# Two cross-attention layers, each followed by routed expert feed-forward blocks

A Trainium2 kernel in raw Bass, and a series of changes to it. Each change is traced through the code, then its result is given.

The kernel runs four phases, A to D: cross-attention, an expert pass, a masked cross-attention and a second expert pass, over NG = 8 groups of TG = 4 tiles of 128 rows. In each phase PE, ACT and DVE, and in A to C Pool as well, run their own instruction streams through `pipeline(..., step)`, where `step(a, m, t)` works on an entering, a middle and a trailing group, each one behind the last. The residual stream x_all stays in SBUF, products go through eight PSUM banks that several stages share, and most working buffers have two slots, chosen by group parity or by expert index. Only semaphores order the engines against each other: a stage posts one with then_inc, and its readers wait for a count, mostly one that `Group.at` computes from the group number.

## The inputs

The reference program's inputs, by name, type and shape:

~~~text
x: float32 [32, 128, 128]
ctx_1024: float32 [32, 77, 128]
mask_SxS2_bk1: bool [128, 77]
g_xattn: float32 [2]
g_ffn: float32 [2]
L0_xattn_w_q: float32 [128, 128]
L0_xattn_w_k: float32 [128, 128]
L0_xattn_w_v: float32 [128, 128]
L0_ffn_Wg: float32 [128, 8]
L0_ffn_W1: float32 [8, 128, 256]
L0_ffn_b1: float32 [8, 256]
L0_ffn_W2: float32 [8, 256, 128]
L0_ffn_b2: float32 [8, 128]
L1_xattn_wq: float32 [128, 128]
L1_xattn_bq: float32 [128]
L1_xattn_wk: float32 [128, 128]
L1_xattn_bk: float32 [128]
L1_xattn_wv: float32 [128, 128]
L1_xattn_bv: float32 [128]
L1_xattn_wo: float32 [128, 128]
L1_xattn_bo: float32 [128]
L1_ffn_W_gate_router: float32 [128, 8]
L1_ffn_expert_bias: float32 [8]
L1_ffn_Wg: float32 [8, 128, 96]
L1_ffn_Wu: float32 [8, 128, 96]
L1_ffn_Wd: float32 [8, 96, 128]
L1_ffn_Wg_s: float32 [128, 96]
L1_ffn_Wu_s: float32 [128, 96]
L1_ffn_Wd_s: float32 [96, 128]
~~~

## The kernel

This version passes the check below. Parts that the changes do not touch are left out, as marked.

~~~python
from contextlib import ExitStack
import concourse.bass as bass
from concourse import mybir
F32 = mybir.dt.float32
F32R = mybir.dt.float32r
BF16 = mybir.dt.bfloat16
F16 = mybir.dt.float16
U8 = mybir.dt.uint8
ALU = mybir.AluOpType
ACT = mybir.ActivationFunctionType
AX = mybir.AxisListType
P = 128
D = 128
NB = 32
TG = 4
NG = NB // TG
GT = TG * P
S2 = 77
SK = 78
GK = TG * SK
E = 8
HC = 2
F1 = 96
FC = 7
NH = 16
DH = 8
HQ = 4
NC4 = NH // HQ
VW = 10
EPS = 1e-5
EPS_ROUTE = 1e-20
MASK_FILL = -998244352.0
TAKEN = -3.0e38
HALF_RANGE = 10.397207708399179
class Group:
    def __init__(self, i, c):
        self.i, self.c, self.parity = i, c, c % 2
    def at(self, n, k):
        return n * self.c + k if self.i is None else self.i * (2 * n) + (n * self.c + k)
# ... lines 40 to 68 left out
WIDTH = dict(wg0=P, b2=P, sel0=E * P, w1=E * HC * P, w2=E * HC * P, wq=NC4 * P, wg1=P, sel1=FC * P,
             wgu=2 * FC * P, wd=FC * P)
WCOL, NW = {}, 0
# ... lines 72 to 74 left out
WPIECE = NW // NG
assert WPIECE * NG == NW and WCOL["wg0"][1] <= WPIECE
def flamingo_kernel(nc, x, ctxT, mask, gates, ident_in, part_in, rank_in, weights, wq0, wk0, wv0T,
# ... lines 78 to 80 left out
    def sb(name, shape, dt=F32):
        return scope[0].enter_context(nc.sbuf_tensor(name, shape, dt))
# ... lines 83 to 86 left out
    def sem(name):
        return ctx.enter_context(nc.semaphore(name))
    with ctx:
        psum = ctx.enter_context(nc.psum_tensor("psum", [P, 8, 512], F32))
# ... lines 91 to 122 left out
        wk1 = sb("wk1", [P, NC4 * P])
        bq1 = sb("bq1", [P, NC4])
        bk1 = sb("bk1", [P, NC4])
        wv1 = sb("wv1", [P, P])
        bv1 = sb("bv1", [S2, P])
        wo1 = sb("wo1", [P, P])
        bo1 = sb("bo1", [1, P])
        ones_row = sb("ones_row", [1, P])
        eb1 = sb("eb1", [P, E])
        mask_u8 = sb("mask_u8", [P, SK], U8)
        mask_f = sb("mask_f", [P, SK])
        mask_bf = sb("mask_bf", [P, SK], BF16)
        some_key = sb("some_key", [P, 1])
        exp_scale = sb("exp_scale", [P, 1])
        ctxg = sb("ctxg", [P, 2, GK])
        stats = sb("stats", [P, 2, TG, 6])
# ... lines 139 to 180 left out
        class LayerNorm:
# ... lines 182 to 191 left out
            def dve_stats(self, v, g):
# ... lines 193 to 195 left out
                for t in range(TG):
                    ins = v.bn_stats(st[:, p, t, :], x_all[:, g.tile(t), :])
# ... lines 198 to 208 left out
            def dve_norm(self, v, g):
# ... lines 210 to 212 left out
                for t in range(TG):
                    ins = v.tensor_scalar(xo[:, p, t, :], x_all[:, g.tile(t), :], m[:, p, t, 0:1],
                                          rs[:, p, t:t + 1], ALU.subtract, ALU.mult)
                ins.then_inc(self.xn_ready, 1)
            def pe_transpose(self, pe, g):
                xo = self.bufs[4]
                pe.wait_ge(self.xn_ready, g.at(1, 1))
                for t in range(TG):
                    ins = pe.transpose(self.bank[:, t * P:(t + 1) * P], xo[:, g.parity, t, :], ident[:])
                ins.then_inc(self.t_ready, 1)
            def act_high(self, a, g):
                a.wait_ge(self.t_ready, g.at(1, 1))
                if self.split:
                    o = xh[:, g.cols(1), :]
                    a.activation(o, self.bank.rearrange("p (a c) -> p a c", a=1), ACT.Copy).then_inc(self.hi_done, 1)
                else:
                    a.activation(self.dst[:, g.parity, :], self.bank, ACT.Copy).then_inc(self.hi_done, 1)
            def dve_low(self, v, g):
                v.wait_ge(self.hi_done, g.at(1, 1))
                v.tensor_tensor(xl[:, g.cols(1), :], self.bank.rearrange("p (a c) -> p a c", a=1),
                                xh[:, g.cols(1), :].bitcast(F32), ALU.subtract).then_inc(self.lo_done, 1)
        class RouterLogits:
            def __init__(self, name, ln, wh, wl, lt_bank, lg_bank):
# ... lines 236 to 240 left out
            def pe_product(self, pe, g):
                pe.wait_ge(self.ln.lo_done, g.at(1, 1))
                h, l = xh[:, g.cols(1), :], xl[:, g.cols(1), :]
                o = self.lt_bank.rearrange("p (a c) -> p a c", a=1)
# ... lines 245 to 247 left out
            def act_copy(self, a, g):
                a.wait_ge(self.lt_ready, g.at(1, 1))
                a.activation(lt_s[:, g.parity, :], self.lt_bank, ACT.Copy).then_inc(self.lt_copied, 1)
            def pe_transpose(self, pe, g):
                pe.wait_ge(self.lt_copied, g.at(1, 1))
                for t in range(TG):
                    ins = pe.transpose(self.lg_bank[:, t * P:(t + 1) * P],
                                       lt_s[:, g.parity, t * P:(t + 1) * P], ident[:])
                ins.then_inc(self.lg_ready, 1)
            def dve_copy(self, v, g):
                v.wait_ge(self.lg_ready, g.at(1, 1))
                v.tensor_copy(logits[:, g.tiles(), :],
                              self.lg_bank.rearrange("p (t e) -> p t e", t=TG)[:, :, 0:E]).then_inc(self.lg_copied, 1)
        def product3(pe, o, wh, wl, h, l, start=True, stop=True):
            pe.matmul(o, wh, h, start=start, stop=False)
# ... lines 263 to 276 left out
        def dve_setup(v):
            k = [0]
            def link(ins):
                k[0] += 1
                ins.then_inc(s_dvec, 1)
                v.wait_ge(s_dvec, k[0])
            v.memset(bias_hr[:], HALF_RANGE)
            v.memset(zero_col[:], 0.0)
            link(v.memset(ones_row[:], 1.0))
            v.wait_ge(s_small, 16 * len(small))
            v.tensor_copy(ident_bf[:], ident[:])
            link(v.tensor_copy(mask_f[:], mask_u8[:]))
            v.tensor_scalar(mask_bf[:], mask_f[:], MASK_FILL, None, ALU.mult)
            link(v.tensor_reduce(some_key[:], mask_f[:, 0:S2], AX.X, ALU.min))
            link(v.tensor_scalar(exp_scale[:], some_key[:], -float(DH) ** -0.5, float(DH) ** -0.5, ALU.mult, ALU.add))
            v.tensor_scalar(bqlo[:], bq1[:], part[:, 0:1], None, ALU.mult)
            v.tensor_scalar(bklo[:], bk1[:], part[:, 1:2], None, ALU.mult).then_inc(s_dve_setup, 1)
        dve_parts.append(dve_setup)
# ... lines 295 to 321 left out
        A = with_a
# ... lines 323 to 334 left out
        def sp_a(sp):
            for g in range(NG):
                if g >= 2:
                    sp.wait_ge(a_v_ready, g - 1)
                sp.dma_start(ctxg[:, g % 2, :], ctxT[:, g * GK:(g + 1) * GK]).then_inc(a_ctx[g % 2], 16)
                if g >= 2:
                    sp.wait_ge(s_split, g - 1)
# ... lines 342 to 344 left out
            def step(a, m, t):
                if t:
                    ln1.pool_rstd(q, t)
                if a:
                    ln0.pool_rstd(q, a)
                    pool_split(q, a)
            pipeline(q, step)
        pool_parts.append(pool_a)
        def pe_a(pe):
            def step(a, m, t):
                if m:
                    p = m.parity
                    pe.wait_ge(ln0.hi_done, m.at(1, 1))
                    pe.wait_ge(a_k_done, m.at(1, 1))
                    if not (m.i is None and m.c == 0):
                        pe.wait_ge(a_sub, m.at(1, 0))
                    for b in range(TG):
                        ins = pe.matmul(bank[3][:, b * SK:(b + 1) * SK], A["xt"][:, p, b * P:(b + 1) * P],
                                        A["k0"][:, p, b * SK:(b + 1) * SK], start=True, stop=True)
                    ins.then_inc(a_s_ready, 1)
                if a:
                    p = a.parity
                    first = a.i is None and a.c == 0
                    pe.wait_ge(a_ctx[p], a.pair(16, 16))
                    if not first:
                        pe.wait_ge(a_k_done, a.at(1, 0))
                        pe.wait_ge(a_v_done, a.at(1, 0))
                        pe.wait_ge(ln0.hi_done, a.at(1, 0))
                    pe.matmul(bank[1][:, 0:GK], w_m0[:], ctxg[:, p, :], start=True, stop=True).then_inc(a_k_ready, 1)
                    for b in range(TG):
                        ins = pe.matmul(bank[2][0:S2, b * P:(b + 1) * P], ctxg[:, p, b * SK:b * SK + S2],
                                        w_wv0[:], start=True, stop=True)
                    ins.then_inc(a_v_ready, 1)
                    ln0.pe_transpose(pe, a)
                if m:
                    p = m.parity
                    pe.wait_ge(a_exp, m.at(1, 1))
                    if not (m.i is None and m.c == 0):
                        pe.wait_ge(a_pt_done, m.at(1, 0))
                    for b in range(TG):
                        ins = pe.transpose(bank[4][0:S2, b * P:(b + 1) * P], A["pr"][:, p, b, :], ident[:])
                    ins.then_inc(a_pt_ready, 1)
                if t:
                    if not (t.i is None and t.c == 0):
                        pe.wait_ge(lg0.lg_copied, t.at(1, 0))
                    ln1.pe_transpose(pe, t)
                if m:
                    p = m.parity
                    pe.wait_ge(a_pt_done, m.at(1, 1))
                    pe.wait_ge(a_v_done, m.at(1, 1))
                    if not (m.i is None and m.c == 0):
                        pe.wait_ge(a_res, m.at(1, 0))
                    for b in range(TG):
                        ins = pe.matmul(bank[5][:, b * P:(b + 1) * P], A["pt"][:, p, b * P:(b + 1) * P],
                                        A["v0"][:, p, b * P:(b + 1) * P], start=True, stop=True)
                    ins.then_inc(a_o_ready, 1)
                if t:
                    if not (t.i is None and t.c == 0):
                        pe.wait_ge(lg0.lt_copied, t.at(1, 0))
                    pe.wait_ge(s_split, t.at(1, 1))
                    lg0.pe_product(pe, t)
                    lg0.pe_transpose(pe, t)
            pipeline(pe, step)
        pe_parts.append(pe_a)
        def act_a(a_):
            def step(a, m, t):
                if a:
                    p = a.parity
                    a_.wait_ge(a_k_ready, a.at(1, 1))
                    a_.activation(A["k0"][:, p, :], bank[1][:, 0:GK], ACT.Copy).then_inc(a_k_done, 1)
                    a_.wait_ge(a_v_ready, a.at(1, 1))
                    a_.activation(A["v0"][:, p, :], bank[2][0:S2, :], ACT.Copy).then_inc(a_v_done, 1)
                    ln0.act_high(a_, a)
                if m:
                    p = m.parity
                    a_.wait_ge(a_sub, m.at(1, 1))
                    a_.activation(A["pr"][:, p, :, :], A["sm"][:, p, :, :], ACT.Exp,
                                  bias=zero_col[:, 0:1], scale=float(D) ** -0.5).then_inc(a_exp, 1)
                    a_.wait_ge(a_pt_ready, m.at(1, 1))
                    a_.activation(A["pt"][:, p, :], bank[4][0:S2, :], ACT.Copy).then_inc(a_pt_done, 1)
                if t:
                    ln1.act_high(a_, t)
                    lg0.act_copy(a_, t)
            pipeline(a_, step)
        act_parts.append(act_a)
        def dve_a(v):
# ... lines 431 to 433 left out
            def step(a, m, t):
                if t:
                    p = t.parity
                    v.wait_ge(a_o_ready, t.at(1, 1))
                    for b in range(TG):
                        ins = v.scalar_tensor_tensor(
                            out=x_all[:, t.tile(b), :], in0=bank[5][:, b * P:(b + 1) * P].rearrange("p (a c) -> p a c", a=1),
                            scalar=A["rg"][:, p, b:b + 1], in1=x_all[:, t.tile(b), :], op0=ALU.mult, op1=ALU.add)
                    ins.then_inc(a_res, 1)
                    wait_apart(v, a_res, t.at(1, 1))
                    ln1.dve_stats(v, t)
                if m:
                    p = m.parity
                    v.wait_ge(a_s_ready, m.at(1, 1))
                    s = bank[3][:, 0:GK].rearrange("p (b k) -> p b k", b=TG)[:, :, 0:S2]
                    link = Link(v, a_ch1, m, 1)
                    link(v.tensor_reduce(A["mx"][:, p, :], s, AX.X, ALU.max))
                    v.tensor_tensor(A["sm"][:, p, :, :], s,
                                    A["mx"][:, p, :].unsqueeze(2).broadcast_to([P, TG, S2]), ALU.subtract).then_inc(a_sub, 1)
                if a:
                    ln0.dve_stats(v, a)
                if t:
                    ln1.dve_norm(v, t)
                if a:
                    if not (a.i is None and a.c < 2):
                        v.wait_ge(ln0.t_ready, a.at(1, -1))
                    ln0.dve_norm(v, a)
                if m:
                    p = m.parity
                    v.wait_ge(a_exp, m.at(1, 1))
                    link = Link(v, a_ch2, m, 2)
                    link(v.tensor_reduce(A["rs"][:, p, :], A["pr"][:, p, :, :], AX.X, ALU.add))
                    link(v.reciprocal(A["ri"][:, p, :], A["rs"][:, p, :]))
                    v.tensor_scalar(A["rg"][:, p, :], A["ri"][:, p, :], tg[:, 0:1], None, ALU.mult).then_inc(a_rg, 1)
                    v.wait_ge(a_rg, m.at(1, 1))
                if t:
                    ln1.dve_low(v, t)
                    lg0.dve_copy(v, t)
# ... lines 472 to 477 left out
            def link(ins):
                k[0] += 1
                ins.then_inc(s_rchain, 1)
                v.wait_ge(s_rchain, k[0])
# ... lines 482 to 527 left out
        def dve_route0(v):
            v.wait_ge(lg0.lg_copied, NG)
            links_used[0] = dve_route(v, 0, 0, 0, rt_b, r1)
        dve_parts.append(dve_route0)
# ... lines 532 to 535 left out
        B = dict(hr=sb("b_hr", [P, 2, HC, GT]), hs=sb("b_hs", [P, 2, HC, GT]),
                 hh=sb("b_hh", [P, 2, HC, GT], F32R), hl=sb("b_hl", [P, 2, HC, GT], F32R),
                 y=sb("b_y", [P, 2, GT]))
        class ExpertPass:
            def __init__(self, name, n, y):
# ... lines 541 to 553 left out
                self.yt_ready = sem(f"{name}_y_transposed")
                self.res = sem(f"{name}_residual_done")
            def first(self, g):
                return g.i is None and g.c == 0
            def before(self, eng, s, g, k, back):
                if g.i is None and self.n * g.c + k - back < 0:
                    return
                eng.wait_ge(s, g.at(self.n, k - back + 1))
            def prev(self, m, t, k):
                return (m, k - 1) if k else (t, self.n - 1)
            def dve_place(self, v, a):
                p = a.parity
                if not (a.i is None and a.c < 2):
                    v.wait_ge(self.st_ready, a.at(1, -1))
                v.tensor_copy(ss[:, p, :, 0:E], sc_h[:, a.tiles(), :].bitcast(F32))
                v.tensor_copy(ss[:, p, :, 32:32 + E], sc_l[:, a.tiles(), :].bitcast(F32)).then_inc(self.ss_ready, 1)
            def pe_place(self, pe, a, misc):
                pe.wait_ge(self.ss_ready, a.at(1, 1))
                for b in range(TG):
                    ins = pe.transpose(misc[:, b * P:(b + 1) * P], ss[:, a.parity, b, :], ident[:])
                ins.then_inc(self.st_ready, 1)
            def act_place(self, a_, a, misc):
                a_.wait_ge(self.st_ready, a.at(1, 1))
                a_.activation(st[:, a.parity, :], misc, ACT.Copy).then_inc(self.st_done, 1)
            def act_high(self, a_, g, k):
                self.before(a_, self.scaled, g, k, 0)
                self.before(a_, self.used, g, k, 2)
                q = (self.n * g.c + k) % 2
                a_.activation(*self.high(q), ACT.Copy).then_inc(self.hi_done, 1)
            def dve_low(self, v, g, k):
                self.before(v, self.hi_done, g, k, 0)
                q = (self.n * g.c + k) % 2
                o, i0, i1 = self.low(q)
                v.tensor_tensor(o, i0, i1, ALU.subtract).then_inc(self.lo_done, 1)
            def act_y(self, a_, t, ybank):
                a_.wait_ge(self.used, t.at(self.n, self.n))
                a_.activation(self.y[:, t.parity, :], ybank, ACT.Copy).then_inc(self.y_done, 1)
            def pe_y(self, pe, t, misc):
                pe.wait_ge(self.y_done, t.at(1, 1))
                for b in range(TG):
                    ins = pe.transpose(misc[:, b * P:(b + 1) * P], self.y[:, t.parity, b * P:(b + 1) * P], ident[:])
                ins.then_inc(self.yt_ready, 1)
            def dve_residual(self, v, t, misc):
                v.wait_ge(self.yt_ready, t.at(1, 1))
                xt = x_all[:, t.tiles(), :]
                v.tensor_tensor(xt, misc.rearrange("p (b c) -> p b c", b=TG), xt, ALU.add).then_inc(self.res, 1)
                wait_apart(v, self.res, t.at(1, 1))
        Z, SBC, Y, MISC = [bank[0:2], bank[2:4]], [bank[4], bank[5]], bank[6], bank[7]
        xb = ExpertPass("b", E, B["y"])
# ... lines 603 to 608 left out
        def pe_b(pe):
            pe.wait_ge(s_split, NG)
            pe.wait_ge(ln1.lo_done, NG)
            def up(g, e):
                q = e % 2
                h, l = xh[:, g.cols(1), :], xl[:, g.cols(1), :]
                xb.before(pe, xb.z_read, g, e, 2)
                for c in range(HC):
                    o = Z[q][c].rearrange("p (a c) -> p a c", a=1)
                    ins = product3(pe, o, w1s(w1h, e, c), w1s(w1l, e, c), h, l)
                ins.then_inc(xb.z_ready, 1)
                if e == 0:
                    pe.wait_ge(xb.st_done, g.at(1, 1))
                xb.before(pe, xb.scaled, g, e, 2)
                pe.matmul(SBC[q], sel0[:, e, :], st[:, g.parity, :], start=True, stop=True).then_inc(xb.bc_ready, 1)
            def down(g, e):
                q = e % 2
                if e == 0:
                    if not xb.first(g):
                        pe.wait_ge(xb.y_done, g.at(1, 0))
                    pe.matmul(Y, b2h, st[:, g.parity, :], start=True, stop=False)
                    pe.matmul(Y, b2l, st[:, g.parity, :], start=False, stop=False)
                xb.before(pe, xb.lo_done, g, e, 0)
                for c in range(HC):
                    ins = product3(pe, Y, w1s(w2h, e, c), w1s(w2l, e, c), Bb["hh"][:, q, c, :], Bb["hl"][:, q, c, :],
                                   start=False, stop=(e == E - 1 and c == HC - 1))
                ins.then_inc(xb.used, 1)
            def place(a):
                if not (a.i is None and a.c < 3):
                    pe.wait_ge(ln2.lo_done, a.at(1, -2))
                xb.pe_place(pe, a, MISC)
            def y_back(a, t):
                if a:
                    pe.wait_ge(xb.st_done, a.at(1, 1))
                elif not xb.first(t):
                    pe.wait_ge(ln2.lo_done, t.at(1, 0))
                xb.pe_y(pe, t, MISC)
            def step(a, m, t):
                if m:
                    up(m, 0)
                if t:
                    down(t, E - 1)
                if m:
                    for e in range(1, E):
                        up(m, e)
                        down(m, e - 1)
                        if e == 1 and a:
                            place(a)
                        if e == 3 and t:
                            y_back(a, t)
                        if e == 6 and t:
                            ln2.pe_transpose(pe, t)
                else:
                    if a:
                        place(a)
                    if t:
                        y_back(a, t)
                        ln2.pe_transpose(pe, t)
            pipeline(pe, step)
        pe_parts.append(pe_b)
        def act_b(a_):
# ... lines 670 to 673 left out
                for c in range(HC):
                    ins = a_.activation(Bb["hr"][:, q, c, :], Z[q][c], ACT.Relu, bias=b1s[:, e, c:c + 1])
                ins.then_inc(xb.z_read, 1)
            def step(a, m, t):
                if m:
                    for e in range(E):
                        relu(m, e)
                        g, k = xb.prev(m, t, e)
                        if g:
                            xb.act_high(a_, g, k)
                        if e == 1 and t:
                            xb.act_y(a_, t, Y)
                        if e == 2 and a:
                            xb.act_place(a_, a, MISC)
                        if e == 7 and t:
                            ln2.act_high(a_, t)
                else:
                    if t:
                        xb.act_high(a_, t, E - 1)
                        xb.act_y(a_, t, Y)
                    if a:
                        xb.act_place(a_, a, MISC)
                    if t:
                        ln2.act_high(a_, t)
            pipeline(a_, step)
        act_parts.append(act_b)
        def dve_b(v):
            v.memset(ss[:], 0.0).then_inc(xb.ss_chain, 1)
            v.wait_ge(xb.ss_chain, 1)
            def scale(g, e):
                q = e % 2
                xb.before(v, xb.z_read, g, e, 0)
                xb.before(v, xb.bc_ready, g, e, 0)
                xb.before(v, xb.hi_done, g, e, 2)
                v.tensor_tensor(Bb["hs"][:, q, :, :], Bb["hr"][:, q, :, :],
                                SBC[q].unsqueeze(1).broadcast_to([P, HC, GT]), ALU.mult).then_inc(xb.scaled, 1)
            def low(g, k):
                xb.before(v, xb.used, g, k, 2)
                xb.dve_low(v, g, k)
            def step(a, m, t):
                if m:
                    for e in range(E):
                        scale(m, e)
                        g, k = xb.prev(m, t, e)
                        if g:
                            low(g, k)
                        if e == 0 and a:
                            xb.dve_place(v, a)
                        if e == 4 and t:
                            xb.dve_residual(v, t, MISC)
                            ln2.dve_stats(v, t)
                        if e == 5 and t:
                            ln2.dve_norm(v, t)
                        if e == 7 and t:
                            ln2.dve_low(v, t)
                else:
                    if a:
                        xb.dve_place(v, a)
                    if t:
                        low(t, E - 1)
                        xb.dve_residual(v, t, MISC)
                        ln2.dve_stats(v, t)
                        ln2.dve_norm(v, t)
                        ln2.dve_low(v, t)
# ... lines 738 to 740 left out
            def step(a, m, t):
                if t:
                    ln2.pool_rstd(q, t)
# ... lines 744 to 746 left out
        NU = 9
        NQ = TG * NC4
        NHALF = NQ // 2
# ... lines 750 to 777 left out
        MU = [bank[5], bank[7]]
        ln3 = LayerNorm("c_ln", M1, (stats, mv, vpe, rstd, xn))
        lg1 = RouterLogits("c_router", ln3, wg1h, wg1l, M1, M1)
        def before(eng, s, n, g, k, back=0, wait=None):
            if g.i is None and n * g.c + k - back < 0:
                return
            if wait:
                wait(eng, s, g.at(n, k - back + 1))
            else:
                eng.wait_ge(s, g.at(n, k - back + 1))
        def lagged(m, t, k):
            return (m, k) if k >= 0 else (t, NQ + k)
        def sp_c(sp):
            for g in range(NG):
                if g < 2:
                    sp.wait_ge(a_v_ready, NG)
                else:
                    sp.wait_ge(u_ready, NU * (g - 1))
                sp.dma_start(ctxg[:, g % 2, :], ctxT[:, g * GK:(g + 1) * GK]).then_inc(c_ctx[g % 2], 16)
        sp_parts.append(sp_c)
        def pe_c(pe):
# ... lines 799 to 816 left out
            def scores(m, h):
# ... lines 818 to 821 left out
                if h % 2 == 0:
                    pe.wait_ge(kb_ready, m.at(TG, b + 1))
                for k in range(2):
                    c = (h % 2) * 2 + k
# ... lines 826 to 830 left out
            def transpose(g, q):
                h = q // 2
                before(pe, s1_exp, NHALF, g, h)
                before(pe, lo_done, NQ, g, q, 2)
                for j in range(HQ):
                    ins = pe.transpose(bank[2 + q % 2][0:S2, j * P:(j + 1) * P],
                                       pf1[:, h % 2, (q % 2) * HQ + j, :], ident[:])
                ins.then_inc(t1_ready, 1)
            def values(g, q):
                b, c = q // NC4, q % NC4
                before(pe, lo_done, NQ, g, q)
                if c == 0:
                    before(pe, o_read, TG, g, b, 1)
                    if b == 0:
                        pe.wait_ge(v_split, g.at(1, 1))
                for j in range(HQ):
                    h = c * HQ + j
                    o = bank[4][:, h * 3 * VW:(h + 1) * 3 * VW]
                    vv = v3[:, g.parity, b, h, :, :].rearrange("p s d -> p (s d)")
                    pe.matmul(o, ph[:, q % 2, j * P:(j + 1) * P], vv, start=True, stop=False)
                    ins = pe.matmul(o, pl_[:, q % 2, j * P:(j + 1) * P], vv, start=False, stop=True)
                ins.then_inc(pv_used, 1)
            def turn_out(t):
                pe.wait_ge(o_done, t.at(TG, TG))
                if not (t.i is None and t.c == 0):
                    pe.wait_ge(lg1.lg_copied, t.at(1, 0))
                for b in range(TG):
                    ins = pe.transpose(M1[:, b * P:(b + 1) * P], on[:, t.parity, b, :], ident[:])
                ins.then_inc(ot_ready, 1)
            def project(t):
                pe.wait_ge(ot_done, t.at(1, 1))
                for b in range(TG):
# ... lines 863 to 866 left out
            def step(a, m, t):
                for i in range(NQ):
                    if m and i % 2 == 0:
                        scores(m, i // 2)
                    g, q = lagged(m, t, i - 3)
                    if g:
                        transpose(g, q)
                    g, q = lagged(m, t, i - 5)
                    if g:
                        values(g, q)
                    if a and 0 <= i - 5 < NU:
                        prepare(a, i - 5)
                    if t and i == 7:
                        turn_out(t)
                    if t and i == 9:
                        project(t)
                    if t and i == 12:
                        ln3.pe_transpose(pe, t)
                    if t and i == 13:
                        lg1.pe_product(pe, t)
                    if t and i == 15:
                        lg1.pe_transpose(pe, t)
            pe.wait_ge(ln2.lo_done, NG)
            pipeline(pe, step)
        pe_parts.append(pe_c)
        def act_c(a_):
# ... lines 893 to 899 left out
            def high(g, q):
                before(a_, t1_ready, NQ, g, q)
                before(a_, pv_used, NQ, g, q, 2)
                a_.activation(ph[:, q % 2, :], bank[2 + q % 2][0:S2, :], ACT.Copy).then_inc(hi_done, 1)
            def exp(m, h):
                before(a_, s1_sub, NHALF, m, h)
# ... lines 906 to 908 left out
            def step(a, m, t):
                for i in range(NQ):
                    g, q = lagged(m, t, i - 3)
                    if g:
                        high(g, q)
                    if m and i % 2 == 1:
                        exp(m, i // 2)
                    if a and 0 <= i - 5 < NU - 1:
                        prepare(a, i - 5)
                    if t and i == 8:
                        a_.wait_ge(ot_ready, t.at(1, 1))
                        a_.activation(ot[:, t.parity, :], M1, ACT.Copy).then_inc(ot_done, 1)
                    if t and i == 12:
                        ln3.act_high(a_, t)
                    if t and i == 14:
                        lg1.act_copy(a_, t)
            pipeline(a_, step)
        act_parts.append(act_c)
        def dve_c(v):
# ... lines 928 to 955 left out
            def low(g, q):
                before(v, hi_done, NQ, g, q)
                before(v, pv_used, NQ, g, q, 2)
                v.tensor_tensor(pl_[:, q % 2, :], bank[2 + q % 2][0:S2, :], ph[:, q % 2, :], ALU.subtract).then_inc(lo_done, 1)
            def combine(g, b):
                before(v, pv_used, NQ, g, NC4 * b + NC4 - 1)
# ... lines 962 to 974 left out
            def step(a, m, t):
                for i in range(NQ):
                    if m and i % 2 == 0:
                        shift(m, i // 2)
                    g, q = lagged(m, t, i - 3)
                    if g:
                        low(g, q)
                    if i % NC4 == 0:
                        g, q = lagged(m, t, i - 8)
                        if g:
                            combine(g, q // NC4)
                    if a and 0 <= i - 6 < NU:
                        prepare(a, i - 6)
                    if t and i == 10:
                        residual(t)
                        ln3.dve_stats(v, t)
                    if t and i == 11:
                        ln3.dve_norm(v, t)
                    if t and i == 13:
                        ln3.dve_low(v, t)
                    if t and i == 15:
                        lg1.dve_copy(v, t)
            pipeline(v, step)
        dve_parts.append(dve_c)
        def pool_c(q_):
            q_.wait_ge(ln2.lo_done, NG)
            q_.memset(kb[:].bitcast(F32), 0.0).then_inc(kb_zero, 1)
            q_.memset(v3[:], 0.0).then_inc(kb_zero, 1)
            q_.wait_ge(kb_zero, 2)
            q_.memset(v3[:, :, :, :, 0, DH:DH + 1], 1.0).then_inc(kb_zero, 1)
            q_.wait_ge(kb_zero, 3)
            def split_values(a):
                before(q_, u_read, NU, a, NU - 1)
                p = a.parity
                link = Link(q_, v_chain, a, 4)
                def heads(t):
                    return t[:].rearrange("p (b h d) -> p b h d", b=TG, h=NH)
                def split(s):
                    return v3[:, p, :, :, s, 0:DH]
                before(q_, pv_used, NQ, a, NQ - 1, 2 * NQ, wait_apart)
                link(q_.tensor_copy(split(0), heads(vf)))
                link(q_.tensor_tensor(heads(vr), heads(vf), split(0), ALU.subtract), wait_apart)
                link(q_.tensor_copy(split(1), heads(vr)))
                link(q_.tensor_tensor(heads(vr2), heads(vr), split(1), ALU.subtract), wait_apart)
                q_.tensor_copy(split(2), heads(vr2)).then_inc(v_split, 1)
                q_.wait_ge(v_split, a.at(1, 1))
            def place_keys(m, b):
                before(q_, u_read, NU, m, 2 * NC4 - 1)
                before(q_, s1_ready, NHALF, m, 2 * b + 1, 4, wait_apart)
                for j in range(HQ):
                    r = slice(4 * DH * j, 4 * DH * (j + 1))
                    ins = q_.tensor_copy(kb[r, b % 2, :, j, :], ks[r, m.parity, :, b, :])
                ins.then_inc(kb_ready, 1)
                q_.wait_ge(kb_ready, m.at(TG, b + 1))
            def step(a, m, t):
                if m:
                    place_keys(m, 0)
                    place_keys(m, 1)
                    place_keys(m, 2)
                    place_keys(m, 3)
                if t:
                    ln3.pool_rstd(q_, t)
                if a:
                    split_values(a)
            pipeline(q_, step)
        pool_parts.append(pool_c)
        new_scope()
        rt = {n: sb(f"r1_{n}_all", [P, NB, E]) for n in ("val", "pick", "tmp", "first", "second", "sig", "wt")}
        B = dict(hr=sb("d_hr", [P, 2, HC, GT]), hs=sb("d_hs", [P, 2, 1, GT]),
                 hh=sb("d_hh", [P, 2, 1, GT], F32R), hl=sb("d_hl", [P, 2, 1, GT], F32R),
# ... lines 1045 to 1050 left out
        def act_route1(a):
            a.wait_ge(lg1.lg_copied, NG)
            a.activation(rt["wt"][:], logits[:], ACT.Exp, bias=zero_col[:, 0:1], scale=-1.0).then_inc(s_re, 1)
        act_parts.append(act_route1)
# ... lines 1055 to 1059 left out
        def pe_d(pe):
            pe.wait_ge(ln3.lo_done, NG)
            def up(g, e):
                q = (FC * g.c + e) % 2
                h, l = xh[:, g.cols(1), :], xl[:, g.cols(1), :]
                xd.before(pe, d_mul, g, e, 2)
                for k in range(2):
                    o = Z[q][k].rearrange("p (a c) -> p a c", a=1)
                    ins = product3(pe, o, gus(wguh, k, e), gus(wgul, k, e), h, l)
                ins.then_inc(xd.z_ready, 1)
                if e == 0:
                    pe.wait_ge(xd.st_done, g.at(1, 1))
                xd.before(pe, xd.scaled, g, e, 2)
                pe.matmul(SBC[q], sel1[:, e, :], st[:, g.parity, :], start=True, stop=True).then_inc(xd.bc_ready, 1)
            def down(g, e):
                q = (FC * g.c + e) % 2
                if e == 0 and not xd.first(g):
                    pe.wait_ge(xd.y_done, g.at(1, 0))
                xd.before(pe, xd.lo_done, g, e, 0)
                product3(pe, Y, wdh[:, e * P:(e + 1) * P], wdl[:, e * P:(e + 1) * P], B["hh"][:, q, 0, :],
                         B["hl"][:, q, 0, :], start=(e == 0), stop=(e == FC - 1)).then_inc(xd.used, 1)
            def place(a):
                if not (a.i is None and a.c < 3):
                    pe.wait_ge(xd.res, a.at(1, -2))
                xd.pe_place(pe, a, MISC)
            def y_back(a, t):
                if a:
                    pe.wait_ge(xd.st_done, a.at(1, 1))
                elif not xd.first(t):
                    pe.wait_ge(xd.res, t.at(1, 0))
                xd.pe_y(pe, t, MISC)
            def step(a, m, t):
                if m:
                    up(m, 0)
                if t:
                    down(t, FC - 1)
                if m:
                    for e in range(1, FC):
                        up(m, e)
                        down(m, e - 1)
                        if e == 1 and a:
                            place(a)
                        if e == 4 and t:
                            y_back(a, t)
                else:
                    if a:
                        place(a)
                    if t:
                        y_back(a, t)
            pipeline(pe, step)
        pe_parts.append(pe_d)
        def act_d(a_):
            def silu(g, e):
                q = (FC * g.c + e) % 2
                xd.before(a_, xd.z_ready, g, e, 0)
                xd.before(a_, d_mul, g, e, 2)
                a_.activation(sg[:, q, 0, :], Z[q][0], ACT.Silu).then_inc(d_silu, 1)
            def step(a, m, t):
                if m:
                    for e in range(FC):
                        silu(m, e)
                        g, k = xd.prev(m, t, e)
                        if g:
                            xd.act_high(a_, g, k)
                        if e == 1 and t:
                            xd.act_y(a_, t, Y)
                        if e == 2 and a:
                            xd.act_place(a_, a, MISC)
                else:
                    if t:
                        xd.act_high(a_, t, FC - 1)
                        xd.act_y(a_, t, Y)
                    if a:
                        xd.act_place(a_, a, MISC)
            pipeline(a_, step)
        act_parts.append(act_d)
        def dve_d(v):
# ... lines 1137 to 1144 left out
            def mul(g, e):
                q = (FC * g.c + e) % 2
                xd.before(v, d_silu, g, e, 0)
                v.tensor_tensor(sg[:, q, 1, :], sg[:, q, 0, :], Z[q][1], ALU.mult).then_inc(d_mul, 1)
            def scale(g, e):
                q = (FC * g.c + e) % 2
                xd.before(v, d_mul, g, e, 0)
                xd.before(v, xd.bc_ready, g, e, 0)
                xd.before(v, xd.hi_done, g, e, 2)
                v.tensor_tensor(B["hs"][:, q, 0, :], sg[:, q, 1, :], SBC[q], ALU.mult).then_inc(xd.scaled, 1)
            def low(g, k):
                xd.before(v, xd.used, g, k, 2)
                xd.dve_low(v, g, k)
            def step(a, m, t):
                if m:
                    for e in range(FC):
                        mul(m, e)
                        g, k = xd.prev(m, t, e)
                        if g:
                            low(g, k)
                        scale(m, e)
                        if e == 0 and a:
                            xd.dve_place(v, a)
                        if e == 5 and t:
                            xd.dve_residual(v, t, MISC)
                else:
                    if a:
                        xd.dve_place(v, a)
                    if t:
                        low(t, FC - 1)
                        xd.dve_residual(v, t, MISC)
            pipeline(v, step)
        dve_parts.append(dve_d)
        def sp_d(sp):
            ov = out.rearrange("b p d -> p b d")
            with sp.Fori(0, NG // 2) as i:
                for c in range(2):
                    g = Group(i, c)
                    sp.wait_ge(xd.res, g.at(1, 1))
                    sp.dma_start(ov[:, g.tiles(), :], x_all[:, g.tiles(), :]).then_inc(s_out[c], 16)
            for c in range(2):
# ... lines 1186 to 1208 left out
_OUT_SHAPE = (NB, P, D)
def kernel(**inputs):
    import numpy as np
    import concourse.bacc as bacc
    from concourse.bass_utils import run_bass_kernel_spmd
    a = {k: np.asarray(v) for k, v in inputs.items()}
    z = lambda *shape: np.zeros(shape, np.float32)
    ctxT = z(D, NB, SK)
    ctxT[:, :, :S2] = a["ctx_1024"].transpose(2, 0, 1)
    mask = np.ones((P, SK), np.uint8)
    mask[:, :S2] = a["mask_SxS2_bk1"].view(np.uint8)
    gates = np.broadcast_to(np.concatenate([a["g_xattn"], a["g_ffn"]])[None, :], (P, 4))
    def stack(w):
        o = np.zeros(w.shape[:-1] + (NC4, HQ, 4, DH), np.float32)
        o[..., 0:3, :] = w.reshape(w.shape[:-1] + (NC4, HQ, 1, DH))
        return o.reshape(w.shape[:-1] + (NC4 * P,))
    def columns(v):
        return stack(v).reshape(NC4, P).T
    def side_by_side(w):
        n = -(-w.shape[0] // P)
# ... lines 1229 to 1255 left out
    for r in range(FC * P):
        e = r // F1
        if e <= E:
            sel1[[e, 32 + e], r // P, r % P] = 1.0
    part["sel0"], part["sel1"] = sel0.reshape(P, -1), sel1.reshape(P, -1)
    lows = z(P, 2)
    rows = np.arange(P) % (4 * DH) // DH
    lows[rows == 2, 0] = 1.0
    lows[rows == 1, 1] = 1.0
    rank = np.broadcast_to(np.arange(E, 0, -1).astype(np.float32)[None, :], (P, E))
    arrays = dict(
        x=a["x"], ctxT=ctxT.reshape(D, -1), mask=mask, gates=gates, ident_in=np.eye(P, dtype=np.float32),
        part_in=lows, rank_in=rank, weights=np.concatenate([part[n] for n in WIDTH], 1),
        wq0=a["L0_xattn_w_q"], wk0=a["L0_xattn_w_k"], wv0T=a["L0_xattn_w_v"].T,
        b1=a["L0_ffn_b1"].reshape(E, HC, P).transpose(2, 0, 1),
        bqs=columns(a["L1_xattn_bq"]), wks=stack(a["L1_xattn_wk"].T), bks=columns(a["L1_xattn_bk"]),
        wvT=a["L1_xattn_wv"].T, bv=np.broadcast_to(a["L1_xattn_bv"][None, :], (S2, D)),
        woT=a["L1_xattn_wo"].T, bo=a["L1_xattn_bo"][None, :],
        ebias=np.broadcast_to(a["L1_ffn_expert_bias"][None, :], (P, E)))
    nc = bacc.Bacc("TRN2", target_bir_lowering=False, num_devices=1)
    maps, args = {}, {}
    for name, v in arrays.items():
        v = np.ascontiguousarray(v)
        maps[f"in_{name}"] = v
        args[name] = nc.dram_tensor(f"in_{name}", v.shape, mybir.dt.from_np(v.dtype), kind="ExternalInput").ap()
    args["out"] = nc.dram_tensor("out_dram", _OUT_SHAPE, F32, kind="ExternalOutput").ap()
# ... lines 1282 to 1285 left out
~~~

## The check

Each version is built for the chip and then run in the instruction-level simulator with its race detector on. The run must end, and the outputs must be finite and agree with the reference within bounds. A version can fail by a data race (a PSUM bank conflict among them), a semaphore race, a deadlock, NaN or inf, wrong values, a read of memory that it has not written, or a refusal by the build. The simulator fills memory that was never written with NaN and refuses most reads of bytes that still belong to an earlier tile.

## Change 1, to the kernel above

~~~diff
--- before.py
+++ after.py
@@ -719,10 +719,10 @@
                             low(g, k)
                         if e == 0 and a:
                             xb.dve_place(v, a)
-                        if e == 4 and t:
+                        if e == 5 and t:
                             xb.dve_residual(v, t, MISC)
                             ln2.dve_stats(v, t)
-                        if e == 5 and t:
+                        if e == 6 and t:
                             ln2.dve_norm(v, t)
                         if e == 7 and t:
                             ln2.dve_low(v, t)
@@ -852,8 +852,6 @@
                 ins.then_inc(pv_used, 1)
             def turn_out(t):
                 pe.wait_ge(o_done, t.at(TG, TG))
-                if not (t.i is None and t.c == 0):
-                    pe.wait_ge(lg1.lg_copied, t.at(1, 0))
                 for b in range(TG):
                     ins = pe.transpose(M1[:, b * P:(b + 1) * P], on[:, t.parity, b, :], ident[:])
                 ins.then_inc(ot_ready, 1)
~~~

The change moves xb.dve_residual and ln2.dve_stats to e == 5 and ln2.dve_norm to e == 6 in dve_b, and drops turn_out's wait on lg1.lg_copied. Two things are to be checked: whether o_done at t's count implies that lg1.dve_copy of the previous group has finished reading M1, and whether ln2.pe_transpose at e == 6 gets xn_ready without the engines waiting in a circle.

lg1.dve_copy(t - 1) is the last read of M1 for group t - 1, and DVE issues it at `i == 15` of the previous step. In the step of t, DVE issues low(t, 15) at i = 2, since i - 3 = -1 gives (t, 15). PE calls values(t, 15) at i = 4 and there waits lo_done at 16t + 16; turn_out stands later on the same queue, at `i == 7`. The Trainium skill's PSUM page calls the VectorE queue strict FIFO, so that count puts dve_copy's read in the past. M1 is free before turn_out even asks for o_done at 4t + 4.

ln2.pe_transpose at `e == 6` waits xn_ready at t + 1, posted by ln2.dve_norm in DVE's iteration 6, behind scale(m, 6) and low(m, 5). Those need up(m, 6), down(m, 3) and ACT's relu(m, 6) and act_high(m, 5). PE issues up(m, 6) and down(m, 5) ahead of the transpose, and ACT first needs the transpose at `e == 7`. dve_residual at 5 needs y_back, which PE issues at 3. Nothing waits in a circle.

Verdict: it passes the check.

Result: the version passed the check.

## Change 2, to the kernel above

~~~diff
--- before.py
+++ after.py
@@ -385,8 +385,6 @@
                         ins = pe.transpose(bank[4][0:S2, b * P:(b + 1) * P], A["pr"][:, p, b, :], ident[:])
                     ins.then_inc(a_pt_ready, 1)
                 if t:
-                    if not (t.i is None and t.c == 0):
-                        pe.wait_ge(lg0.lg_copied, t.at(1, 0))
                     ln1.pe_transpose(pe, t)
                 if m:
                     p = m.parity
@@ -399,8 +397,6 @@
                                         A["v0"][:, p, b * P:(b + 1) * P], start=True, stop=True)
                     ins.then_inc(a_o_ready, 1)
                 if t:
-                    if not (t.i is None and t.c == 0):
-                        pe.wait_ge(lg0.lt_copied, t.at(1, 0))
                     pe.wait_ge(s_split, t.at(1, 1))
                     lg0.pe_product(pe, t)
                     lg0.pe_transpose(pe, t)
@@ -559,8 +555,8 @@
                 if g.i is None and self.n * g.c + k - back < 0:
                     return
                 eng.wait_ge(s, g.at(self.n, k - back + 1))
-            def prev(self, m, t, k):
-                return (m, k - 1) if k else (t, self.n - 1)
+            def prev(self, m, t, k, back=1):
+                return (m, k - back) if k >= back else (t, self.n + k - back)
             def dve_place(self, v, a):
                 p = a.parity
                 if not (a.i is None and a.c < 2):
~~~

The change drops two waits in pe_a, on lg0.lg_copied before ln1.pe_transpose and on lg0.lt_copied before lg0.pe_product, and gives prev a back argument with default 1. Two things are to be checked: whether ln1.xn_ready implies that the previous group's lg0.dve_copy has finished, and whether the previous lg0.act_copy has finished reading lt_bank before lg0.pe_product overwrites it.

ln1.pe_transpose waits xn_ready at t + 1. ln1.dve_norm(t) posts it with its last tensor_scalar. In dve_a's step, lg0.dve_copy is the final call, so lg0.dve_copy(t - 1) was issued in the previous step, ahead of dve_norm(t). The Trainium skill's PSUM page states that VectorE's queue is strict FIFO, so xn_ready at t + 1 implies that the copy's read of lg_bank is over. ln1.dve_low(t - 1) stands before that copy and had itself waited for ACT's hi_done, so those reads are over too.

The dropped wait before lg0.pe_product asked for lt_copied at `t.at(1, 0)`, which is t. lg0.pe_transpose(t - 1) is PE's last call in the previous step, and its `pe.wait_ge(self.lt_copied, g.at(1, 1))` for group t - 1 asks for (t - 1) + 1 = t. PE has therefore passed that very count, and act_copy(t - 1) has read lt_bank.

`prev` with back = 1 returns (m, k - 1) for k >= 1 and (t, n - 1) for k = 0, the same pairs as before.

Verdict: it passes the check.

Result: the version passed the check.

## Change 3, to the kernel above

This one passes the check and is taken as given; some later changes start from it.

~~~diff
--- before.py
+++ after.py
@@ -129,7 +129,7 @@
         bo1 = sb("bo1", [1, P])
         ones_row = sb("ones_row", [1, P])
         eb1 = sb("eb1", [P, E])
-        mask_u8 = sb("mask_u8", [P, SK], U8)
+        mask_u8 = sb("mask_u8", [P, S2], U8)
         mask_f = sb("mask_f", [P, SK])
         mask_bf = sb("mask_bf", [P, SK], BF16)
         some_key = sb("some_key", [P, 1])
@@ -281,11 +281,12 @@
                 ins.then_inc(s_dvec, 1)
                 v.wait_ge(s_dvec, k[0])
             v.memset(bias_hr[:], HALF_RANGE)
+            v.memset(mask_f[:, S2:SK], 0.0)
             v.memset(zero_col[:], 0.0)
             link(v.memset(ones_row[:], 1.0))
             v.wait_ge(s_small, 16 * len(small))
             v.tensor_copy(ident_bf[:], ident[:])
-            link(v.tensor_copy(mask_f[:], mask_u8[:]))
+            link(v.tensor_copy(mask_f[:, 0:S2], mask_u8[:]))
             v.tensor_scalar(mask_bf[:], mask_f[:], MASK_FILL, None, ALU.mult)
             link(v.tensor_reduce(some_key[:], mask_f[:, 0:S2], AX.X, ALU.min))
             link(v.tensor_scalar(exp_scale[:], some_key[:], -float(DH) ** -0.5, float(DH) ** -0.5, ALU.mult, ALU.add))
@@ -385,8 +386,6 @@
                         ins = pe.transpose(bank[4][0:S2, b * P:(b + 1) * P], A["pr"][:, p, b, :], ident[:])
                     ins.then_inc(a_pt_ready, 1)
                 if t:
-                    if not (t.i is None and t.c == 0):
-                        pe.wait_ge(lg0.lg_copied, t.at(1, 0))
                     ln1.pe_transpose(pe, t)
                 if m:
                     p = m.parity
@@ -399,8 +398,6 @@
                                         A["v0"][:, p, b * P:(b + 1) * P], start=True, stop=True)
                     ins.then_inc(a_o_ready, 1)
                 if t:
-                    if not (t.i is None and t.c == 0):
-                        pe.wait_ge(lg0.lt_copied, t.at(1, 0))
                     pe.wait_ge(s_split, t.at(1, 1))
                     lg0.pe_product(pe, t)
                     lg0.pe_transpose(pe, t)
@@ -634,8 +631,6 @@
                                    start=False, stop=(e == E - 1 and c == HC - 1))
                 ins.then_inc(xb.used, 1)
             def place(a):
-                if not (a.i is None and a.c < 3):
-                    pe.wait_ge(ln2.lo_done, a.at(1, -2))
                 xb.pe_place(pe, a, MISC)
             def y_back(a, t):
                 if a:
@@ -852,8 +847,6 @@
                 ins.then_inc(pv_used, 1)
             def turn_out(t):
                 pe.wait_ge(o_done, t.at(TG, TG))
-                if not (t.i is None and t.c == 0):
-                    pe.wait_ge(lg1.lg_copied, t.at(1, 0))
                 for b in range(TG):
                     ins = pe.transpose(M1[:, b * P:(b + 1) * P], on[:, t.parity, b, :], ident[:])
                 ins.then_inc(ot_ready, 1)
@@ -1079,8 +1072,6 @@
                 product3(pe, Y, wdh[:, e * P:(e + 1) * P], wdl[:, e * P:(e + 1) * P], B["hh"][:, q, 0, :],
                          B["hl"][:, q, 0, :], start=(e == 0), stop=(e == FC - 1)).then_inc(xd.used, 1)
             def place(a):
-                if not (a.i is None and a.c < 3):
-                    pe.wait_ge(xd.res, a.at(1, -2))
                 xd.pe_place(pe, a, MISC)
             def y_back(a, t):
                 if a:
@@ -1215,8 +1206,6 @@
     z = lambda *shape: np.zeros(shape, np.float32)
     ctxT = z(D, NB, SK)
     ctxT[:, :, :S2] = a["ctx_1024"].transpose(2, 0, 1)
-    mask = np.ones((P, SK), np.uint8)
-    mask[:, :S2] = a["mask_SxS2_bk1"].view(np.uint8)
     gates = np.broadcast_to(np.concatenate([a["g_xattn"], a["g_ffn"]])[None, :], (P, 4))
     def stack(w):
         o = np.zeros(w.shape[:-1] + (NC4, HQ, 4, DH), np.float32)
@@ -1264,7 +1253,7 @@
     lows[rows == 1, 1] = 1.0
     rank = np.broadcast_to(np.arange(E, 0, -1).astype(np.float32)[None, :], (P, E))
     arrays = dict(
-        x=a["x"], ctxT=ctxT.reshape(D, -1), mask=mask, gates=gates, ident_in=np.eye(P, dtype=np.float32),
+        x=a["x"], ctxT=ctxT.reshape(D, -1), mask=a["mask_SxS2_bk1"], gates=gates, ident_in=np.eye(P, dtype=np.float32),
         part_in=lows, rank_in=rank, weights=np.concatenate([part[n] for n in WIDTH], 1),
         wq0=a["L0_xattn_w_q"], wk0=a["L0_xattn_w_k"], wv0T=a["L0_xattn_w_v"].T,
         b1=a["L0_ffn_b1"].reshape(E, HC, P).transpose(2, 0, 1),
~~~

## Change 4, on top of change 3

~~~diff
--- before.py
+++ after.py
@@ -1141,7 +1141,7 @@
                 q = (FC * g.c + e) % 2
                 xd.before(v, d_mul, g, e, 0)
                 xd.before(v, xd.bc_ready, g, e, 0)
-                xd.before(v, xd.hi_done, g, e, 2)
+                xd.before(v, xd.lo_done, g, e, 2)
                 v.tensor_tensor(B["hs"][:, q, 0, :], sg[:, q, 1, :], SBC[q], ALU.mult).then_inc(xd.scaled, 1)
             def low(g, k):
                 xd.before(v, xd.used, g, k, 2)
@@ -1156,7 +1156,7 @@
                         scale(m, e)
                         if e == 0 and a:
                             xd.dve_place(v, a)
-                        if e == 5 and t:
+                        if e == 6 and t:
                             xd.dve_residual(v, t, MISC)
                 else:
                     if a:
~~~

The change makes scale in dve_d wait on xd.lo_done instead of xd.hi_done, and moves xd.dve_residual from e == 5 to e == 6. Two things are to be checked: whether the low that posts the awaited xd.lo_done is always issued on DVE before that scale, and whether xd.dve_residual at e == 6 finishes reading MISC before the next place overwrites it.

DVE's iteration e in dve_d runs mul(m, e), then low on `xd.prev(m, t, e)`, then scale(m, e). scale asks for lo_done at 7m + e - 1, the count of the low two products back. For e >= 2 that is low(m, e - 2), issued in iteration e - 1. For e = 1 it is low(t, 6), issued at e = 0, and for e = 0 it is low(m - 1, 5), issued at e = 6 of the previous step. Group 0 skips the first two. So the awaited low always stands earlier on the queue. It had itself waited hi_done for the same product, so the count also covers act_high's read of that hs slot.

FC is 7, so `e == 6` is the last iteration and dve_residual is still issued in every step that has a t. Its yt_ready comes from y_back at PE's `e == 4`, which needs no later DVE work. The next place waits ss_ready, posted by dve_place at e = 0 of the following step. The Trainium skill calls VectorE's queue strict FIFO, so the residual has read MISC before that count arrives.

Verdict: it passes the check.

Result: the version passed the check.

## Change 5, to the kernel above

~~~diff
--- before.py
+++ after.py
@@ -979,8 +979,8 @@
                     g, q = lagged(m, t, i - 3)
                     if g:
                         low(g, q)
-                    if i % NC4 == 0:
-                        g, q = lagged(m, t, i - 8)
+                    if i % NC4 == 1:
+                        g, q = lagged(m, t, i - 9)
                         if g:
                             combine(g, q // NC4)
                     if a and 0 <= i - 6 < NU:
@@ -1017,7 +1017,6 @@
                 link(q_.tensor_copy(split(1), heads(vr)))
                 link(q_.tensor_tensor(heads(vr2), heads(vr), split(1), ALU.subtract), wait_apart)
                 q_.tensor_copy(split(2), heads(vr2)).then_inc(v_split, 1)
-                q_.wait_ge(v_split, a.at(1, 1))
             def place_keys(m, b):
                 before(q_, u_read, NU, m, 2 * NC4 - 1)
                 before(q_, s1_ready, NHALF, m, 2 * b + 1, 4, wait_apart)
@@ -1025,17 +1024,17 @@
                     r = slice(4 * DH * j, 4 * DH * (j + 1))
                     ins = q_.tensor_copy(kb[r, b % 2, :, j, :], ks[r, m.parity, :, b, :])
                 ins.then_inc(kb_ready, 1)
-                q_.wait_ge(kb_ready, m.at(TG, b + 1))
             def step(a, m, t):
                 if m:
                     place_keys(m, 0)
                     place_keys(m, 1)
                     place_keys(m, 2)
+                if m:
                     place_keys(m, 3)
+                if a:
+                    split_values(a)
                 if t:
                     ln3.pool_rstd(q_, t)
-                if a:
-                    split_values(a)
             pipeline(q_, step)
         pool_parts.append(pool_c)
         new_scope()
~~~

The change runs combine one iteration later in dve_c, puts split_values before ln3.pool_rstd in pool_c, and drops Pool's closing waits on v_split and kb_ready. Two things are to be checked: whether combine posts o_read for values without first needing, through low, a pv_used that values must post, and whether split_values gets its u_read count without needing ln3.pool_rstd first.

combine(g, b - 1) now sits at i = 4b + 5, behind low(g, 4b + 2). That low waits pv_used at 16g + 4b + 1, from values(g, 4b), and values(g, 4b) waits o_read at 4g + b, from that combine. The circle first closes at values(0, 4), i = 9.

split_values(a) waits u_read at 9a + 9. PE issues prepare(a, 8) at i = 13, behind ln3.pe_transpose, which needs dve_norm and so ln3.pool_rstd, now queued behind split_values. This second circle needs a step with a t.

Pool breaks before either. split_values(0) ends with `q_.tensor_copy(split(2), heads(vr2)).then_inc(v_split, 1)` on S2 = 77 partitions, where core 2 reads 32-47. place_keys(0, 0) then waits u_read at 8, already passed, and skips s1_ready since 1 - 4 < 0. Its j = 1 copy starts at partition 32, and core 0, counted from the copy's first partition, takes its first 16. The GPSIMD page says consecutive Pool instructions are no barrier between cores. Without the v_split wait, cores 2 and 0 can read partitions 32-47 together, before kb_ready's first count lets scores begin. The check counts even two reads of the same partitions by different cores as a race.

Verdict: it fails with a data race.

Result: the version failed with a data race.

~~~text
RaceCondition: Serialization hazard (Pool instruction with Q7 core 2 reading SBUF partitions 32-47 then Pool instruction with Q7 core 0 reading SBUF partitions 32-47): the earlier instruction is Pool instruction #102 and engine Pool is only synchronized with Pool instructions through #101 when the current instruction issues; two Q7 cores both reading, or both writing, the same 16 SBUF partitions at the same time can corrupt data and hang the Pool engine (seen on trn2 hardware). Make the Pool engine wait for the earlier instruction's completion before it issues the current one.
Earlier instruction:
I-301 :  PL TensorCopy wait:S[c_values_chain]>=4 out=[dt.bfloat16@c_v3_set+20:[[3840, 77], [30, 64], [1, 8]]] in=[dt.float32@c_vr2_set:[[512, 77], [1, 512]]]  update:S[c_values_split]++1
Current instruction:
[cut]
~~~

## Change 6, on top of change 4

~~~diff
--- before.py
+++ after.py
@@ -26,6 +26,7 @@
 DH = 8
 HQ = 4
 NC4 = NH // HQ
+LAG = 3
 VW = 10
 EPS = 1e-5
 EPS_ROUTE = 1e-20
@@ -556,8 +557,8 @@
                 if g.i is None and self.n * g.c + k - back < 0:
                     return
                 eng.wait_ge(s, g.at(self.n, k - back + 1))
-            def prev(self, m, t, k):
-                return (m, k - 1) if k else (t, self.n - 1)
+            def prev(self, m, t, k, back=1):
+                return (m, k - back) if k >= back else (t, self.n + k - back)
             def dve_place(self, v, a):
                 p = a.parity
                 if not (a.i is None and a.c < 2):
@@ -639,21 +640,19 @@
                     pe.wait_ge(ln2.lo_done, t.at(1, 0))
                 xb.pe_y(pe, t, MISC)
             def step(a, m, t):
-                if m:
-                    up(m, 0)
-                if t:
-                    down(t, E - 1)
-                if m:
-                    for e in range(1, E):
+                for e in range(E if m else LAG):
+                    if m:
                         up(m, e)
-                        down(m, e - 1)
-                        if e == 1 and a:
-                            place(a)
-                        if e == 3 and t:
-                            y_back(a, t)
-                        if e == 6 and t:
-                            ln2.pe_transpose(pe, t)
-                else:
+                    g, k = xb.prev(m, t, e, LAG)
+                    if g:
+                        down(g, k)
+                    if m and e == 1 and a:
+                        place(a)
+                    if m and e == 4 and t:
+                        y_back(a, t)
+                    if m and e == 7 and t:
+                        ln2.pe_transpose(pe, t)
+                if not m:
                     if a:
                         place(a)
                     if t:
@@ -672,12 +671,12 @@
             def step(a, m, t):
                 if m:
                     for e in range(E):
+                        if e == LAG and t:
+                            xb.act_y(a_, t, Y)
                         relu(m, e)
                         g, k = xb.prev(m, t, e)
                         if g:
                             xb.act_high(a_, g, k)
-                        if e == 1 and t:
-                            xb.act_y(a_, t, Y)
                         if e == 2 and a:
                             xb.act_place(a_, a, MISC)
                         if e == 7 and t:
@@ -714,10 +713,10 @@
                             low(g, k)
                         if e == 0 and a:
                             xb.dve_place(v, a)
-                        if e == 4 and t:
+                        if e == 5 and t:
                             xb.dve_residual(v, t, MISC)
                             ln2.dve_stats(v, t)
-                        if e == 5 and t:
+                        if e == 6 and t:
                             ln2.dve_norm(v, t)
                         if e == 7 and t:
                             ln2.dve_low(v, t)
@@ -1080,19 +1079,17 @@
                     pe.wait_ge(xd.res, t.at(1, 0))
                 xd.pe_y(pe, t, MISC)
             def step(a, m, t):
-                if m:
-                    up(m, 0)
-                if t:
-                    down(t, FC - 1)
-                if m:
-                    for e in range(1, FC):
+                for e in range(FC if m else LAG):
+                    if m:
                         up(m, e)
-                        down(m, e - 1)
-                        if e == 1 and a:
-                            place(a)
-                        if e == 4 and t:
-                            y_back(a, t)
-                else:
+                    g, k = xd.prev(m, t, e, LAG)
+                    if g:
+                        down(g, k)
+                    if m and e == 1 and a:
+                        place(a)
+                    if m and e == 5 and t:
+                        y_back(a, t)
+                if not m:
                     if a:
                         place(a)
                     if t:
@@ -1108,12 +1105,12 @@
             def step(a, m, t):
                 if m:
                     for e in range(FC):
+                        if e == LAG and t:
+                            xd.act_y(a_, t, Y)
                         silu(m, e)
                         g, k = xd.prev(m, t, e)
                         if g:
                             xd.act_high(a_, g, k)
-                        if e == 1 and t:
-                            xd.act_y(a_, t, Y)
                         if e == 2 and a:
                             xd.act_place(a_, a, MISC)
                 else:
~~~

The change makes down trail up by LAG iterations in pe_b and pe_d, and moves act_y, y_back, ln2.pe_transpose and dve_b's residual and norm to fit. Two things are to be checked: whether the two slots of hh and hl suffice for every wait on used to be met, and whether act_y reads Y after the group's last down and before the next group's first.

act_high(m, e - 1) waits used at 8m + e - 2, from down(m, e - 3), which PE issues in iteration e right after up(m, e). That up needs z_read and scaled of e - 2, and the down needs low(m, e - 3), which waits for used of e - 5 and hi_done of e - 3, both posted without this act_high, so two slots suffice. act_y at `e == LAG` waits used at 8t + 8, posted by down(t, 7) in PE's e = 2, and down(m, 0) at e = 3 waits y_done at m. Y is read between the groups.

The break is in dve_b. low(m, 0) reads hs slot 0 at e = 1, and scale(m, 2) overwrites it, waiting hi_done at 8m + 1, which covers only act_high's read. In the version it starts from, up(m, 2) followed down(m, 0), which waits lo_done at 8m + 1, so bc_ready at 8m + 3 carried low's completion. Now down(m, 0) follows up(m, 3), and no awaited count covers low. The race detector finds hs written over an unfinished read, first in group 0. The check asks for an awaited count here although both instructions stand on DVE's own queue.

Verdict: it fails with a data race.

Result: the version failed with a data race.

~~~text
RaceCondition: Single-core race (core 0)
WRITE(b_hs) without proper synchronization with prior op READ(b_hs) which is DVE instruction #338, but this WRITE is only synchronized with DVE instructions through #336.
Prior Instruction I-2195 : DVE TensorTensor wait:S[b_hidden_high]>=1 out=[dt.float32r@b_hl_set:[[2048, 128], [1, 1024]]] in=[dt.float32@b_hs_set:[[2048, 128], [1, 1024]], dt.float32@b_hh_set:[[2048, 128], [1, 1024]]] op=AluOpType.subtract  update:S[b_hidden_low]++1
Current Instruction I-2199 : DVE TensorTensor wait:S[b_hidden_high]>=1 out=[dt.float32@b_hs_set:[[2048, 128], [1, 1024]]] in=[dt.float32@b_hr_set:[[2048, 128], [1, 1024]], dt.float32@psum_set+2048:[[4096, 128], [0, 2], [1, 512]]] op=AluOpType.mult  update:S[b_hidden_scaled]++1
~~~

## Change 7, on top of change 3

~~~diff
--- before.py
+++ after.py
@@ -699,7 +699,7 @@
                 q = e % 2
                 xb.before(v, xb.z_read, g, e, 0)
                 xb.before(v, xb.bc_ready, g, e, 0)
-                xb.before(v, xb.hi_done, g, e, 2)
+                xb.before(v, xb.lo_done, g, e, 2)
                 v.tensor_tensor(Bb["hs"][:, q, :, :], Bb["hr"][:, q, :, :],
                                 SBC[q].unsqueeze(1).broadcast_to([P, HC, GT]), ALU.mult).then_inc(xb.scaled, 1)
             def low(g, k):
~~~

The change makes scale in dve_b wait on xb.lo_done instead of xb.hi_done before it overwrites a slot of hs. Two things are to be checked: whether the low that posts the awaited xb.lo_done is always issued on DVE before that scale, and whether xb.lo_done at that count implies that xb.act_high has finished reading the same slot of hs.

DVE's iteration e in dve_b issues scale(m, e) first and then low on `xb.prev(m, t, e)`, which is low(m, e - 1) for e >= 1. scale now asks for lo_done at 8m + e - 1, the count of the low two products back. For e >= 2 that is low(m, e - 2), issued in iteration e - 1. For e = 1 it is low(t, 7), issued at e = 0, and for e = 0 it is low(m - 1, 6), issued at e = 7 of the previous step. Group 0 skips the wait for e < 2. The awaited low is always ahead on the queue with its own waits passed, so it completes without needing the scale.

E is 8, so q = e % 2 gives the product two back the same hs slot. dve_low for product k begins with `self.before(v, self.hi_done, g, k, 0)`, and act_high posts hi_done on its completion. lo_done at 8m + e - 1 therefore implies hi_done at 8m + e - 1, the count the old wait asked for. Both readers of the slot, act_high and low, are done before scale writes it.

Verdict: it passes the check.

Result: the version passed the check.
